# A change to a kernel

A Trainium2 kernel in Tile. Each change is traced through the code before it is run; then its result is given, and at the end why.

## The kernel

This version passes the check below. Parts that the changes do not touch are left out, as marked.

~~~python
from contextlib import ExitStack
import concourse.bass as bass
import concourse.tile as tile
from concourse import mybir
from concourse.bass import ds
from concourse.masks import make_identity
from concourse._compat import with_exitstack
F32 = mybir.dt.float32
BF16 = mybir.dt.bfloat16
I32 = mybir.dt.int32
AF = mybir.ActivationFunctionType
OP = mybir.AluOpType
AX = mybir.AxisListType
DVE = mybir.EngineType.DVE
PSUM = bass.MemoryType.PSUM
DRAM = bass.MemoryType.DRAM
P = 128
# ... lines 18 to 21 left out
TC = 16
CC = P * TC
NL = CC // P
WC = 144
WS = 32
CAP = 32
GS = 5
J = 6
# ... lines 30 to 32 left out
def gnn_kernel(ctx, tc, x, src, dst, ea, ew, W1, b1, W2, b2, fcw, fcrw, attn, loopw, out):
    nc = tc.nc
    N, D = x.shape
    E = src.shape[0]
    assert D == P
    NB = -(-N // P)
    NP = max(N + WC, NB * P)
    tail = N - (NB - 1) * P
    blocks = [(b, P if b < NB - 1 else tail) for b in range(NB)]
    chunks512 = [(c, min(512, N - c)) for c in range(0, N, 512)]
# ... lines 43 to 48 stand in the diff
    G = GP + GS
    F = 5
    NF = G * F + GS
    firsts = [min(max(c * CC * N // E, 0), N - 1) for c in range(NC)]
    lows = [max(f - SLACK, 0) for f in firsts]
    highs = [min(f + SLACK, N - 1) for f in firsts]
    NK = max(min(h + WC - 1, N - 1) // P - l // P + 1 for l, h in zip(lows, highs))
    NK = min(NK, NB)
    blos = [min(l // P, NB - NK) for l in lows]
    const = ctx.enter_context(tc.tile_pool(name="const", bufs=1))
    dram = ctx.enter_context(tc.tile_pool(name="dram", bufs=1, space=DRAM))
    keep = ctx.enter_context(tc.tile_pool(name="keep", bufs=1))
# ... lines 61 to 69 left out
    ident = const.tile([P, P], F32, name="ident")
    make_identity(nc, ident)
    identb = const.tile([P, P], BF16, name="identb")
    nc.vector.tensor_copy(identb, ident)
    WJ = WC + J
    iota_i = const.tile([P, WJ], I32, name="iota_i")
    nc.gpsimd.iota(iota_i, pattern=[[1, WJ]], base=0, channel_multiplier=0)
    iota = const.tile([P, WJ], F32, name="iota")
    nc.vector.tensor_copy(iota, iota_i)
    iotab = const.tile([P, WJ], BF16, name="iotab")
    nc.vector.tensor_copy(iotab, iota_i)
    iota_t = const.tile([P, P, TC], BF16, name="iota_t")
    nc.vector.tensor_copy(iota_t, iota_i[:, :P, None].to_broadcast([P, P, TC]))
    iotap_i = const.tile([P, 2], I32, name="iotap_i")
    nc.gpsimd.iota(iotap_i, pattern=[[0, 2]], base=0, channel_multiplier=1)
    nc.vector.tensor_scalar(iotap_i[:, 1:2], iotap_i[:, 1:2], WS - 1, None, op0=OP.bitwise_and)
    iotap2 = const.tile([P, 2], F32, name="iotap2")
    nc.vector.tensor_copy(iotap2, iotap_i)
    iotap, iotaq = iotap2[:, 0:1], iotap2[:, 1:2]
    trib = const.tile([P, P], BF16, name="trib")
    nc.vector.tensor_scalar(trib, iota[:, :P], iotap, None, op0=OP.is_gt)
# ... lines 91 to 99 stand in the diff
    nc.vector.memset(ones, 1.0)
    eps = const.tile([P, 1], F32, name="eps")
    nc.vector.memset(eps, EPS)
    pad = const.tile([P, 1], F32, name="pad")
    nc.vector.tensor_scalar(pad, iotap, float(crem // TC), None, op0=OP.is_ge)
    vecs = const.tile([5, D], F32, name="vecs")
    nc.scalar.dma_start(vecs[0:1, :], b1[None, :])
    nc.scalar.dma_start(vecs[1:2, :], b2[None, :])
    nc.scalar.dma_start(vecs[2:5, :], attn.rearrange("o (k d) -> (o k) d", k=3))
    w1 = const.tile([P, D], F32, name="w1")
    w2 = const.tile([P, D], F32, name="w2")
    wfT = const.tile([P, D + 2], F32, name="wfT")
    wfrT = const.tile([P, D], F32, name="wfrT")
    wfl = const.tile([P, D], F32, name="wfl")
    ar_row = const.tile([P, D], F32, name="ar_row")
    cols = const.tile([P, 5], F32, name="cols")
    slow_r = const.tile([1, 1], I32, name="slow_r")
    cbase_r = const.tile([1, NC], I32, name="cbase_r")
    dinv = keep.tile([P, NB], F32, name="dinv")
    sdst = keep.tile([P, NC, G], F32, name="sdst")
    swt = keep.tile([P, NC, G], F32, name="swt")
    sidx = keep.tile([P, NC, GS], I32, name="sidx")
    pm = keep.tile([P, NC, TC], BF16, name="pm")
    pg = keep.tile([P, NC, TC], BF16, name="pg")
    dlb = keep.tile([P, NC, TC], BF16, name="dlb")
    rels = keep.tile([P, NC, NL], F32, name="rels")
# ... lines 126 to 136 stand in the diff
        if cut:
            eng.dma_start(to[0:cut, :], body[0:cut, :])
        if cut < CF:
            eng.dma_start(to[cut:CF, :], body[cut:CF, :])
        eng.dma_start(to[CF:NC, 0:crem], of[None, CF * CC : E])
        eng.dma_start(to[CF:NC, crem:CC, None], of[None, E - 1 : E, None].to_broadcast([1, CC - crem, 1]))
    def store_blocks(eng, table, of, b0, n):
        b1_ = min(b0 + n, NB)
        full = min(b1_, NB - 1)
        if full > b0:
            eng.dma_start(table[b0 * P : full * P, :].rearrange("(b p) f -> p b f", p=P), of[:, : full - b0, :])
        if b1_ == NB:
            eng.dma_start(table[(NB - 1) * P : N, :], of[:tail, NB - 1 - b0, :])
    def load_blocks(to, of):
        full = (NB - 1) * P
        nc.scalar.dma_start(to[:, : NB - 1, :], of[0:full, :].rearrange("(b p) f -> p b f", p=P))
        nc.scalar.dma_start(to[:tail, NB - 1, :], of[full:N, :])
    def by_partition(pool, put, cut):
        for t0 in range(0, TC, 8):
            ps = pool.tile([P, 8, 64], F32, name="mm")
            for t in range(8):
                nc.tensor.transpose(ps[:, t, :NC], cut(t0 + t), ident[:NC, :NC])
            put(slice(t0, t0 + 8), ps[:, :, :NC].rearrange("p t c -> p c t"))
    def parts(to, of, eng):
        for k in range(3):
            nc.vector.tensor_copy(to(k), of)
            if k < 2:
                eng.tensor_sub(of, of, to(k))
# ... lines 165 to 168 left out
    def transpose_blocks(pool, to, of):
        for b0 in range(0, NB, 4):
            ps = pool.tile([P, 512], F32, name="mm")
            some = blocks[b0 : b0 + 4]
            for b, nb in some:
                nc.tensor.transpose(ps[:, (b - b0) * P : (b - b0) * P + nb], of[:nb, b, :], ident[:nb, :nb])
            n = sum(nb for _, nb in some)
            nc.scalar.copy(to[:, b0 * P : b0 * P + n], ps[:, :n])
    def invert(deg, pool):
# ... lines 178 to 180 left out
        nc.vector.tensor_scalar(dinv, pos, -1.0, 1.0, op0=OP.mult, op1=OP.add)
# ... lines 182 to 187 left out
        nc.vector.tensor_scalar(fix, fix, -0.5, 1.5, op0=OP.mult, op1=OP.add)
        nc.vector.tensor_mul(dinv, dinv, fix)
        nc.vector.tensor_mul(dinv, dinv, pos)
    def dinv_rows(pool, b0):
        ps = pool.tile([P, 512], F32, name="mm")
        for b, nb in blocks[b0 : b0 + 4]:
            nc.tensor.transpose(ps[:, (b - b0) * P : (b - b0) * P + nb],
                                dinv[:nb, b : b + 1].to_broadcast([nb, P]), ident[:nb, :nb])
        return ps
    def split_hot(hot, of, b0, pool):
        left = pool.tile([P, 4, D], F32, name="low", bufs=2)
        nc.vector.tensor_copy(hot[:, b0 : b0 + 4, 0, :], of)
        nc.gpsimd.tensor_sub(left, of, hot[:, b0 : b0 + 4, 0, :])
        nc.vector.tensor_copy(hot[:, b0 : b0 + 4, 1, :], left)
        nc.gpsimd.tensor_sub(hot[:, b0 : b0 + 4, 2, :], left, hot[:, b0 : b0 + 4, 1, :])
    def table_of(inT, w, table, hot, acc, pool, wp):
        for b0 in range(0, NB, 4):
            some = blocks[b0 : b0 + 4]
            ps = pool.tile([P, 4, D], F32, name="mm")
# ... lines 207 to 215 left out
            ps = pool.tile([P, 512], F32, name="mm")
# ... lines 217 to 224 left out
    def pick(c, mask, hot, table, ps_g, wp):
# ... lines 226 to 235 left out
            got = wp.tile([P, 4, D], F32, name="got", bufs=4)
# ... lines 237 to 246 left out
        nc.vector.tensor_tensor(wm[:, :GP, :], iota[:, None, :WC].to_broadcast([P, GP, WC]),
                                sdst[:, c, :GP, None].to_broadcast([P, GP, WC]), op=OP.is_equal)
        for g in range(GP, G):
            nc.vector.tensor_scalar(wm[:, g, :], iota[:, :WC], sdst[:, c, g : g + 1], swt[:, c, g : g + 1],
                                    op0=OP.is_equal, op1=OP.mult)
        return rows, wm
    def scatter(held, acc, at, ps_w):
        rows, wm = held
        ps = ps_w.tile([P, WC], F32, name="win")
        for g in range(G):
            nc.tensor.matmul(ps, rows[g], wm[:, g, :], start=g == 0, stop=g == G - 1)
        nc.vector.tensor_add(acc[:, ds(at, WC)], acc[:, ds(at, WC)], ps)
# ... lines 259 to 269 left out
    with tc.tile_pool(name="prep", bufs=1) as prep, tc.tile_pool(name="ps_p", bufs=3, space=PSUM) as ps_mm, \
            tc.tile_pool(name="ps_s", bufs=2, space=PSUM) as ps_sm:
        dst_i = prep.tile([NC, CC], I32, name="dst_i")
        src_i = prep.tile([NC, CC], I32, name="src_i")
        ew_f = prep.tile([NC, CC], F32, name="ew_f")
        load_rows(nc.sync, dst_i, dst)
        load_rows(nc.scalar, ew_f, ew)
        load_rows(nc.sync, src_i, src)
        wf = prep.tile([P, D], F32, name="wf")
        wfr = prep.tile([P, D], F32, name="wfr")
        wl = prep.tile([P, D], F32, name="wl")
        for to, of in ((w1, W1), (w2, W2), (wf, fcw), (wfr, fcrw), (wl, loopw)):
            nc.scalar.dma_start(to, of)
        cols_ps = ps_sm.tile([P, 5], F32, name="sm")
        nc.tensor.transpose(cols_ps, vecs, ident[:5, :5])
        nc.vector.tensor_copy(cols, cols_ps)
        dst_f = prep.tile([NC, CC], F32, name="dst_f")
        nc.vector.tensor_copy(dst_f, dst_i)
        src_f = prep.tile([NC, CC], F32, name="src_f")
        nc.gpsimd.tensor_copy(src_f, src_i)
        nc.vector.tensor_tensor(dst_i[:, : CC - 1], dst_f[:, : CC - 1], dst_f[:, 1:], op=OP.is_gt)
        nc.vector.tensor_reduce(odd[:NC, 0:1], dst_i[:, : CC - 1], AX.X, OP.max)
        ends = prep.tile([NC, 2], F32, name="ends")
        nc.vector.tensor_reduce(ends[:, 0:1], dst_f, AX.X, OP.min)
        nc.vector.tensor_reduce(ends[:, 1:2], dst_f, AX.X, OP.max)
        rows_ps = ps_sm.tile([1, 2, P], F32, name="sm")
        for k in range(2):
            nc.tensor.transpose(rows_ps[:, k, :NC], ends[:, k : k + 1], ident[:NC, :NC])
        erow = prep.tile([1, 2, NC], F32, name="erow")
# ... lines 299 to 305 stand in the diff
            nc.gpsimd.memset(lim[:, 1, c : c + 1], float(highs[c]))
            nc.gpsimd.memset(lim[:, 2, c : c + 1], float(blos[c]))
        nc.vector.tensor_tensor(brow, erow[:, 0, :], lim[:, 0, :], op=OP.max)
        nc.vector.tensor_tensor(brow, brow, lim[:, 1, :], op=OP.min)
        nc.vector.tensor_copy(cbase_r, brow)
        nc.vector.tensor_tensor(bad[:, 0, 1:], erow[:, 1, : NC - 1], erow[:, 0, 1:], op=OP.is_gt)
# ... lines 312 to 327 stand in the diff
        bb = prep.tile([P, 2, NC], F32, name="bb")
        nc.vector.tensor_copy(bb, bb_ps)
        def cut_of(rows):
            view = rows.rearrange("c (p t) -> c t p", t=TC)
            return lambda t: view[:, t, :]
        by_partition(ps_mm, lambda t, ps: nc.vector.tensor_tensor(
            relc[:, :, t], ps, bb[:, 0, :, None].to_broadcast([P, NC, 8]), op=OP.subtract), cut_of(dst_f))
        wts = prep.tile([P, NC, TC], F32, name="wts")
        by_partition(ps_mm, lambda t, ps: nc.scalar.copy(wts[:, :, t], ps), cut_of(ew_f))
        pw = prep.tile([P, 1], F32, name="pw")
        nc.vector.tensor_scalar(pw, pad, -1.0, 1.0, op0=OP.mult, op1=OP.add)
        nc.vector.tensor_scalar(wts[:, NC - 1, :], wts[:, NC - 1, :], pw[:, 0:1], None, op0=OP.mult)
        s_i = prep.tile([P, NC, TC], I32, name="s_i")
        by_partition(ps_mm, lambda t, ps: nc.vector.tensor_copy(s_i[:, :, t], ps), cut_of(src_f))
        dl = prep.tile([P, NC, TC], F32, name="dl")
        nc.vector.tensor_tensor(dl, relc, relc[:, :, 0:1].to_broadcast([P, NC, TC]), op=OP.subtract)
        nc.vector.tensor_reduce(odd[:, 5:6], dl.rearrange("p c t -> p (c t)"), AX.X, OP.max)
        nc.vector.tensor_scalar(odd[:, 5:6], odd[:, 5:6], float(J), None, op0=OP.is_ge)
        nc.vector.tensor_copy(dlb, dl)
        nc.vector.tensor_scalar_add(bpj, relc[:, :, 0], float(J))
        v = prep.tile([P, NC, J], F32, name="v")
        eq = prep.tile([P, NC, TC], F32, name="eq")
        for j in range(J):
            nc.vector.scalar_tensor_tensor(eq, dl, float(j), wts, op0=OP.is_equal, op1=OP.mult)
            nc.vector.tensor_reduce(v[:, :, j], eq, AX.X, OP.add)
        parts(lambda k: v3[:, :, :, k], v, nc.vector)
        b_i = prep.tile([P, NC, TC], I32, name="b_i")
        k_i = prep.tile([P, NC, TC], I32, name="k_i")
# ... lines 356 to 363 left out
        nc.vector.tensor_scalar(sub, k_i, 32.0, None, op0=OP.mult)
        p99 = prep.tile([P, 1], F32, name="p99")
        nc.vector.tensor_scalar(p99, pad, NOWHERE, None, op0=OP.mult)
        for to in (blk, grp):
            nc.vector.tensor_scalar(to[:, NC - 1, :], to[:, NC - 1, :], p99[:, 0:1], None, op0=OP.add)
        parts(lambda k: rec[:, :, :, 2 + k], wts, nc.gpsimd)
        d_i = prep.tile([P, NC], I32, name="d_i")
        d_f = prep.tile([P, NC], F32, name="d_f")
        nc.vector.tensor_tensor(d_i, relc[:, :, 0], bb[:, 0, :], op=OP.add)
        nc.vector.tensor_scalar(d_i, d_i, 7, None, op0=OP.arith_shift_right)
        nc.vector.tensor_tensor(d_f, d_i, bb[:, 1, :], op=OP.subtract)
        nc.vector.tensor_tensor(oh5, iota[:, None, :NK].to_broadcast([P, NC, NK]),
                                d_f[:, :, None].to_broadcast([P, NC, NK]), op=OP.is_equal)
        ps = ps_mm.tile([P, 4, D], F32, name="mm")
        nc.tensor.transpose(ps[:, 0, :], wf, ident)
        nc.tensor.transpose(ps[:, 1, :], wfr, ident)
        nc.tensor.matmul(ps[:, 2, :], wf, wl, start=True, stop=True)
        nc.tensor.matmul(ps[:, 3, :], cols[:, 4:5].to_broadcast([P, P]), wfr, start=True, stop=True)
        for k, to in enumerate((wfT[:, :D], wfrT, wfl, ar_row)):
            nc.scalar.copy(to, ps[:, k, :])
        asd_ps = ps_sm.tile([P, 2], F32, name="sm")
# ... lines 385 to 389 left out
    with tc.tile_pool(name="xs0", bufs=1) as xp, tc.tile_pool(name="ps_d", bufs=3, space=PSUM) as ps_mm, \
            tc.tile_pool(name="ps_dw", bufs=2, space=PSUM) as ps_w:
# ... lines 392 to 394 left out
        transpose_blocks(ps_mm, xT, xs0)
        deg3 = xp.tile([3, NP], F32, name="deg3")
        nc.gpsimd.memset(deg3, 0.0)
        for c in range(NC):
# ... lines 399 to 403 left out
            at = cbase_of(c)
# ... lines 405 to 407 left out
        ps = ps_w.tile([P, NB], F32, name="win")
# ... lines 409 to 416 left out
    with tc.tile_pool(name="sort", bufs=2) as sp, tc.tile_pool(name="conv", bufs=2) as wp, \
            tc.tile_pool(name="ps_r", bufs=1, space=PSUM) as ps_r, tc.tile_pool(name="ps_c", bufs=1, space=PSUM) as ps_c, \
            tc.tile_pool(name="ps_g", bufs=3, space=PSUM) as ps_g, tc.tile_pool(name="ps_w", bufs=2, space=PSUM) as ps_w:
# ... lines 420 to 422 left out
        for c0 in range(0, NC, BATCH):
# ... lines 424 to 427 left out
            for c in cs:
# ... lines 429 to 438 left out
                for h in range(2):
                    ks = slice(h * HB, h * HB + HB)
                    full = ps[:, h, : HB * TC].rearrange("p (k t) -> p k t", t=TC)
                    nc.tensor.matmul(full, trib, oh[:, ks, :], start=True, stop=False)
                    nc.tensor.matmul(full[:, :, 8:16], onesb, oh[:, ks, 0:8], start=False, stop=False)
                    for of, m, w in ((a2, 2, 4), (a4, 4, 2), (a8, 8, 1)):
                        to = full.rearrange("p k (b i) -> p k b i", b=m)[:, :, :, w : 2 * w]
# ... lines 446 to 461 left out
            nc.vector.scalar_tensor_tensor(o, blk[:, some, :], NOWHERE, o, op0=OP.is_lt, op1=OP.mult)
            nc.vector.tensor_tensor_scan(k_.rearrange("p c t -> p (c t)"), go_on[:, :n, :].rearrange("p c t -> p (c t)"),
                                         o.rearrange("p c t -> p (c t)"), 0.0, op0=OP.mult, op1=OP.add)
# ... lines 465 to 471 left out
            nc.vector.tensor_tensor(k_, k_, pre[:, 0, :n, None].to_broadcast([P, n, TC]), op=OP.add)
            k_i = sp.tile([P, BATCH, TC], I32, name="k_i")
            m_i = sp.tile([P, BATCH, TC], I32, name="m_i")
# ... lines 475 to 478 left out
            nc.vector.tensor_tensor(t_, m_i[:, :n, :], r_, op=OP.subtract)
            nc.vector.tensor_mul(t_, t_, o)
            nc.vector.tensor_add(pm[:, some, :], r_, t_)
            nc.vector.scalar_tensor_tensor(t_, k_i[:, :n, :], float(GP), grp[:, some, :], op0=OP.add, op1=OP.subtract)
# ... lines 483 to 485 left out
            for c in cs:
                ohm = sp.tile([P, P, TC], BF16, name="ohm")
                nc.vector.tensor_tensor(ohm, iota_t, pm[:, c, None, :].to_broadcast([P, P, TC]), op=OP.is_equal)
                ohg = sp.tile([P, TC, G], BF16, name="ohg")
                nc.vector.tensor_tensor(ohg, iotab[:, None, :G].to_broadcast([P, TC, G]),
                                        pg[:, c, :, None].to_broadcast([P, TC, G]), op=OP.is_equal)
                put = sp.tile([P, TC, NF], BF16, name="put")
                nc.vector.tensor_tensor(put[:, :, : G * F].rearrange("p t (g f) -> p t g f", f=F),
                                        ohg[:, :, :, None].to_broadcast([P, TC, G, F]),
                                        rec[:, c, :, None, :].to_broadcast([P, TC, G, F]), op=OP.mult)
                nc.vector.tensor_tensor(put[:, :, G * F :], ohg[:, :, GP:],
                                        blk[:, c, :, None].to_broadcast([P, TC, GS]), op=OP.mult)
# ... lines 498 to 507 left out
            nc.vector.scalar_tensor_tensor(sidx[:, some, :], slots[:, :n, G * F :], float(P), field[:, :, GP:, 0],
                                           op0=OP.mult, op1=OP.add)
            for c in cs:
                mask = wp.tile([P, GP * P], BF16, name="mask", bufs=3)
                own_r = wp.tile([P, GP * P], BF16, name="own_r", bufs=2)
                for g0 in range(0, GP, 4):
                    m = min(4, GP - g0)
                    ps = ps_g.tile([P, 4, P], F32, name="g")
                    for g in range(m):
                        nc.tensor.matmul(ps[:, g, :], sr[:, c - c0, g0 + g : g0 + g + 1].to_broadcast([P, P]), identb,
                                         start=True, stop=True)
                    nc.scalar.copy(own_r[:, g0 * P : (g0 + m) * P], ps[:, :m, :])
                nc.vector.tensor_scalar(mask, own_r, iotap, None, op0=OP.is_equal)
# ... lines 521 to 523 left out
    with tc.tile_pool(name="ps_e", bufs=3, space=PSUM) as ps_mm:
        scaled(acc1, ps_mm)
    for c, n in chunks512:
        nc.scalar.activation(acc1[:, c : c + n], acc1[:, c : c + n], AF.Relu, bias=cols[:, 0:1])
    leftB = ctx.enter_context(ExitStack())
    acc2 = leftB.enter_context(tc.tile_pool(name="accp2", bufs=1)).tile([P, NP], F32, name="acc2")
    with tc.tile_pool(name="tab2", bufs=2) as wp, tc.tile_pool(name="ps_t", bufs=3, space=PSUM) as ps_mm:
        table_of(acc1, w2, g2, hot, acc2, ps_mm, wp)
    rightA.close()
    with tc.tile_pool(name="conv2", bufs=2) as wp, tc.tile_pool(name="arp", bufs=2) as ap_, \
# ... lines 534 to 548 stand in the diff
            d_k = rp.tile([NC, P], I32, name="d_k")
            nc.vector.tensor_scalar(d_k, dv[:, :, 0], 127, None, op0=OP.bitwise_and)
            nc.vector.tensor_copy(d_b, d_k)
            nc.sync.dma_start(drow[:, :], d_b)
            ds_ = d_f.rearrange("c (s p) -> c s p", p=P)
            off = rp.tile([NC, NL], F32, name="off")
            nc.vector.tensor_copy(off, ds_[:, :, 0])
            yield
            nc.vector.tensor_tensor(ds_, ds_, off[:, :, None].to_broadcast([NC, NL, P]), op=OP.subtract)
            offc = rp.tile([NC, NL], F32, name="offc")
            nc.vector.tensor_tensor(offc, off, off[:, 0:1].to_broadcast([NC, NL]), op=OP.subtract)
            yield
            nc.vector.tensor_reduce(odd[:NC, 2:3], d_f, AX.X, OP.max)
            nc.vector.tensor_scalar(odd[:NC, 2:3], odd[:NC, 2:3], float(WS), None, op0=OP.is_ge)
            yield
            by_partition(ps_mm, lambda t, ps: nc.scalar.copy(rels[:, :, t], ps), lambda t: ds_[:, t, :])
            ps = ps_mm.tile([P, NL // 4, 64], F32, name="mm")
            for s in range(NL):
                q = s % 4
                nc.tensor.matmul(ps[WS * q : WS * q + WS, s // 4, :NC], offc[:, s : s + 1].to_broadcast([NC, WS]),
                                 ident[:NC, :NC], start=True, stop=True)
            nc.vector.tensor_scalar(place, ps[:, :, :NC], iotaq, None, op0=OP.add)
            yield
            s_i = rp.tile([NC, CC], I32, name="s_i", tag="i")
            load_rows(nc.sync, s_i, src)
            s_k = rp.tile([NC, CC], I32, name="s_k")
            nc.vector.tensor_scalar(s_k, s_i, 127, None, op0=OP.bitwise_and)
            yield
            s_b = rp.tile([NC, CC], BF16, name="s_b")
            nc.vector.tensor_copy(s_b, s_k)
            nc.sync.dma_start(srow[:, :], s_b)
            yield
            nc.vector.tensor_scalar(s_i, s_i, 7, None, op0=OP.arith_shift_right)
            yield
            nc.vector.tensor_copy(d_f, s_i)
            by_partition(ps_mm, lambda t, ps: nc.scalar.copy(blks[:, :, t], ps), lambda t: ds_[:, t, :])
        work = row_work()
        def edge_dots(c):
            k = min(NL, -(-(E - c * CC) // P))
            et = ap_.tile([P, NL, D], F32, name="et")
            if c == CF:
                full = crem // P
                nc.vector.memset(et, 0.0)
                if full:
                    nc.sync.dma_start(et[:, :full, :], ea[c * CC : c * CC + full * P, :].rearrange("(s p) f -> p s f", p=P))
                if crem % P:
                    nc.sync.dma_start(et[: crem % P, full, :], ea[c * CC + full * P : E, :])
# ... lines 596 to 602 stand in the diff
            nc.sync.dma_start(mask, masks[c])
            new = pick(c, mask, hot, g2, ps_g, wp)
            if held is not None:
                scatter(held, acc2, cbase_of(c - 1), ps_w)
            held = new
            edge_dots(c)
            next(work, None)
        scatter(held, acc2, cbase_of(NC - 1), ps_w)
        for _ in work:
            pass
    with tc.tile_pool(name="ps_f", bufs=3, space=PSUM) as ps_mm:
        scaled(acc2, ps_mm)
    SG = max(k for k in range(1, P + 1) if E % k == 0)
    with tc.tile_pool(name="slow", bufs=1) as sl, tc.tile_pool(name="ps_o", bufs=2, space=PSUM) as ps_mm:
        nc.vector.tensor_reduce(odd[:, 6:7], spilled, AX.X, OP.max)
        nc.vector.tensor_scalar(odd[:, 6:7], odd[:, 6:7], float(GS * P), None, op0=OP.is_gt)
        nc.vector.tensor_reduce(odd[:, 7:8], odd[:, 0:7], AX.X, OP.max)
        ps = ps_mm.tile([1, P], F32, name="mm")
        nc.tensor.transpose(ps, odd[:, 7:8], ident)
        any_ = sl.tile([1, 1], F32, name="any_")
        nc.vector.tensor_reduce(any_, ps, AX.X, OP.max)
        nc.vector.tensor_copy(slow_r, any_)
        slow = nc.values_load(slow_r[0:1, 0:1], min_val=0, max_val=1, skip_runtime_bounds_check_because=safe)
        def column(of, e, dtype, name):
            t = sl.tile([SG, 1], dtype, name=name)
            nc.sync.dma_start(t, of[ds(e, SG)].rearrange("(e o) -> e o", o=1))
            return t
        def over_edges(table, acc):
            with tc.For_i(0, E, SG) as e:
                d_i = column(dst, e, I32, "d_i")
                w_e = column(ew, e, F32, "w_e")
                if table is None:
                    rows = ones
                else:
                    s_i = column(src, e, I32, "s_i")
# ... lines 638 to 640 left out
                d_f = sl.tile([SG, 1], F32, name="d_f")
                nc.vector.tensor_copy(d_f, d_i)
                with tc.For_i(0, NB * P, P) as at:
                    m = sl.tile([SG, P], F32, name="m")
                    nc.vector.tensor_scalar(m, iota[:SG, :P], d_f[:, 0:1], w_e[:, 0:1], op0=OP.is_equal, op1=OP.mult)
                    ps = ps_mm.tile([P, P], F32, name="mm")
                    nc.tensor.matmul(ps, rows[:SG, :], m, start=True, stop=True)
                    nc.vector.tensor_add(acc[:, ds(at, P)], acc[:, ds(at, P)], ps)
                    nc.vector.tensor_scalar_sub(d_f, d_f, float(P))
        with tc.If(slow > 0):
# ... lines 651 to 654 left out
            ps = ps_mm.tile([P, NB], F32, name="mm")
            for b, nb in blocks:
                nc.tensor.matmul(ps[:nb, b : b + 1], acc2[0:1, b * P : b * P + nb], ones[0:1, 0:1], start=True, stop=True)
# ... lines 658 to 663 left out
            transpose_blocks(ps_mm, acc2, xs1)
            table_of(acc2, w1, g1, None, acc, ps_mm, sl)
            over_edges(g1, acc)
            scaled(acc, ps_mm)
            for c, n in chunks512:
                nc.scalar.activation(acc[:, c : c + n], acc[:, c : c + n], AF.Relu, bias=cols[:, 0:1])
            table_of(acc, w2, g2, None, acc2, ps_mm, sl)
            over_edges(g2, acc2)
            scaled(acc2, ps_mm)
    for c, n in chunks512:
        nc.scalar.activation(acc2[:, c : c + n], acc2[:, c : c + n], AF.Sigmoid, bias=cols[:, 1:2])
    adp = keep.tile([P, 2, 3, NB + 1], BF16, name="adp")
    def own_share(acc, x1T, pool):
        for c, n in chunks512:
            ps = pool.tile([P, 512], F32, name="mm")
# ... lines 679 to 683 left out
    with tc.tile_pool(name="xsp", bufs=1) as xp, tc.tile_pool(name="ps_x1", bufs=4, space=PSUM) as ps_mm:
# ... lines 685 to 688 left out
        for b, nb in blocks:
            ps = ps_mm.tile([P, D], F32, name="mm")
            nc.tensor.transpose(ps[:nb, :], acc2[:, b * P : b * P + nb], ident)
# ... lines 692 to 696 left out
        nc.scalar.activation(rstd, mv[:, :, 1], AF.Sqrt, bias=eps)
        nc.vector.reciprocal(rstd, rstd)
        for b, nb in blocks:
            nc.vector.tensor_scalar(xs[:nb, b, :], xs[:nb, b, :], mv[:nb, b, 0:1], rstd[:nb, b : b + 1],
                                    op0=OP.subtract, op1=OP.mult)
        store_blocks(nc.scalar, x1d, xs, 0, NB)
        x1T = xp.tile([P, NP], F32, name="x1T")
        transpose_blocks(ps_mm, x1T, xs)
        asd = xp.tile([P, NB, 2], F32, name="asd")
        nc.vector.memset(asd, 0.0)
        for b0 in range(0, NB, 2):
# ... lines 708 to 710 left out
            ps = ps_mm.tile([P, 2, D + 2], F32, name="mm")
# ... lines 712 to 717 left out
                store_blocks(nc.sync, zd, st, b4, 4)
                if b4 < BP:
                    split_hot(hot, st, b4, xp)
        nc.sync.dma_start(asd_d[:, :].rearrange("(b p) k -> p b k", p=P), asd)
        nc.vector.memset(adp, 0.0)
        parts(lambda k: adp[:, :, k, :NB], asd.rearrange("p b k -> p k b"), nc.vector)
        own_share(sum_x, x1T, ps_mm)
    leftB.close()
# ... lines 726 to 732 stand in the diff
                ps = ps_l.tile([P, 3, NB], F32, name="l")
                nc.tensor.matmul(ps, wide[:, P + j : 2 * P + j], adp[:, 1, :, :NB], start=True, stop=j == 0)
                if j:
                    nc.tensor.matmul(ps, wide[:, j : P + j], adp[:, 1, :, 1:], start=False, stop=True)
                nc.scalar.copy(a_d[:, :, j, :], ps)
            dk = ar_.tile([P, NC * P], BF16, name="dk")
            nc.scalar.dma_start(dk, drow.rearrange("(o c) p -> o (c p)", o=1).to_broadcast([P, NC * P]))
            nc.vector.tensor_scalar(dk, dk, iotap, None, op0=OP.is_equal)
            near = ar_.tile([P, NC, J], F32, name="near")
            for c0 in range(0, NC, 16):
# ... lines 743 to 748 left out
                got = ar_.tile([P, 16, J, NK], F32, name="got")
                nc.vector.tensor_tensor(got[:, :n], ps[:, :n], oh5[:, c0 : c0 + n, None, :].to_broadcast([P, n, J, NK]),
                                        op=OP.mult)
                nc.vector.tensor_reduce(near[:, c0 : c0 + n, :], got[:, :n], AX.X, OP.add)
            one = ar_.tile([P, NC, TC], F32, name="one")
            for j in range(J):
                to = one if j else adg
                nc.vector.scalar_tensor_tensor(to, dlb, float(j), near[:, :, j : j + 1].to_broadcast([P, NC, TC]),
                                               op0=OP.is_equal, op1=OP.mult)
# ... lines 758 to 769 stand in the diff
                view = ps[:, :, : 8 * NB].rearrange("p h (s b) -> p h s b", b=NB)
                for s in range(NL):
                    for k in range(3):
                        nc.tensor.matmul(view[:, s // 8, s % 8, :], mk[:, s * P : (s + 1) * P], adp[:, 0, k, :NB],
# ... lines 774 to 812 stand in the diff
                for k in range(2):
# ... lines 814 to 845 stand in the diff
            tc.tile_pool(name="ps_r3", bufs=1, space=PSUM) as ps_r, tc.tile_pool(name="ps_p3", bufs=1, space=PSUM) as ps_p, \
            tc.tile_pool(name="ps_c3", bufs=1, space=PSUM) as ps_c:
        def shares(c):
            ohm = mp.tile([P, P, TC], BF16, name="ohm", bufs=1)
            nc.vector.tensor_tensor(ohm, iota_t, pm[:, c, None, :].to_broadcast([P, P, TC]), op=OP.is_equal)
            ohg = mp.tile([P, TC, G], BF16, name="ohg", bufs=1)
            nc.vector.tensor_tensor(ohg, iotab[:, None, :G].to_broadcast([P, TC, G]),
                                    pg[:, c, :, None].to_broadcast([P, TC, G]), op=OP.is_equal)
            put = mp.tile([P, TC, G, 3], BF16, name="put")
            nc.vector.tensor_tensor(put, ohg[:, :, :, None].to_broadcast([P, TC, G, 3]),
                                    al3[:, c, :, None, :].to_broadcast([P, TC, G, 3]), op=OP.mult)
# ... lines 857 to 859 left out
            nc.vector.tensor_reduce(swt[:, c, :], ps, AX.X, OP.add)
        def edge_part(c):
            k = min(NL, -(-(E - c * CC) // P))
            et = mp.tile([P, NL, D], F32, name="et")
            full = k if c < CF else crem // P
            if full:
                nc.sync.dma_start(et[:, :full, :], ea[c * CC : c * CC + full * P, :].rearrange("(s p) f -> p s f", p=P))
            if full < k:
                nc.sync.dma_start(et[: crem % P, full, :], ea[c * CC + full * P : E, :])
# ... lines 869 to 875 stand in the diff
            ps = ps_r.tile([P, NL // 4, D], F32, name="r")
            for s in range(k):
                p = P if s < full else crem % P
                q = WS * (s % 4)
                nc.tensor.matmul(ps[q : q + WS, s // 4, :], ms[:p, s, :], et[:p, s, :], start=True, stop=True)
            sw = mp.tile([P, NL // 4, D], F32, name="sw")
            ng, rest = divmod(k, 4)
            if ng:
                nc.scalar.copy(sw[:, :ng, :], ps[:, :ng, :])
            if rest:
                nc.scalar.copy(sw[: WS * rest, ng, :], ps[: WS * rest, ng, :])
            ps = ps_p.tile([P, WC], F32, name="p")
            sizes = [P] * ng + ([WS * rest] if rest else [])
            for g, p in enumerate(sizes):
# ... lines 890 to 892 left out
        for c in range(NC):
# ... lines 894 to 901 left out
            at = cbase_of(c)
            nc.vector.tensor_add(sum_r[:, ds(at, WC)], sum_r[:, ds(at, WC)], ps)
        scatter(held, sum_x, cbase_of(NC - 1), ps_w)
    hotp.close()
    with tc.tile_pool(name="slow2", bufs=1) as sl, tc.tile_pool(name="ps_y", bufs=1, space=PSUM) as ps_mm, \
            tc.tile_pool(name="ps_y2", bufs=1, space=PSUM) as ps_m2:
        with tc.If(slow > 0):
            col = sl.tile([P, NB], F32, name="col")
            den = sl.tile([P, NP], F32, name="den")
            def scores(e, with_max):
                d_i = sl.tile([SG, 1], I32, name="d_i")
                s_i = sl.tile([SG, 1], I32, name="s_i")
                nc.sync.dma_start(d_i, dst[ds(e, SG)].rearrange("(e o) -> e o", o=1))
                nc.sync.dma_start(s_i, src[ds(e, SG)].rearrange("(e o) -> e o", o=1))
                two = sl.tile([SG, 2, 2], F32, name="two")
                for k, i in enumerate((s_i, d_i)):
# ... lines 918 to 924 left out
                nc.vector.tensor_reduce(sc, pr, AX.X, OP.add)
                nc.vector.tensor_add(sc, sc, two[:, 0, 0:1])
                nc.vector.tensor_add(sc, sc, two[:, 1, 1:2])
                nc.vector.scalar_tensor_tensor(sc, sc, SLOPE, sc, op0=OP.mult, op1=OP.max)
                d_f = sl.tile([SG, 1], F32, name="d_f")
                nc.vector.tensor_copy(d_f, d_i)
                if not with_max:
                    return d_f, None, er, sc
# ... lines 933 to 940 left out
                return d_f, zr, er, sc
            nc.vector.memset(col, FLOOR)
            with tc.For_i(0, E, SG) as e:
                d_f, _, _, sc = scores(e, False)
# ... lines 945 to 949 left out
                    ps = ps_mm.tile([P, SG], F32, name="mm")
# ... lines 951 to 959 left out
            with tc.For_i(0, E, SG) as e:
                d_f, zr, er, sc = scores(e, True)
# ... lines 962 to 979 left out
    with tc.tile_pool(name="fin", bufs=1) as fp, tc.tile_pool(name="ps_z", bufs=4, space=PSUM) as ps_mm:
# ... lines 981 to 986 left out
            agg = ps_mm.tile([P, D], F32, name="mm")
# ... lines 988 to 1018 left out
~~~

## The check

Each version is built for the chip and then run in the instruction-level simulator with its race detector on. The run must end, and the outputs must be finite and agree with the reference within bounds. A version can fail by a data race, a semaphore race, a deadlock, NaN or inf, wrong values, a read of memory that it has not written, or a refusal by the build. The simulator fills memory that was never written with NaN and refuses most reads of bytes that still belong to an earlier tile. Tile gives a tile its slot at its first write; tiles of one tag take their slots in the order in which the code first writes them, while other ready work may be reordered; a deadlock over slots is found when the kernel is built.

## Change 1, to the kernel above

~~~diff
--- before.py
+++ after.py
@@ -43,6 +43,8 @@
     CF, crem = divmod(E, CC)
     assert crem % TC == 0 and 0 < crem
     NC = CF + 1
+    HC = CC // 2
+    assert 2 <= NC <= 64 and HC < crem
     GP = N // P // 4
     BP = 4 * GP
     HB = BP // 2
@@ -91,9 +93,14 @@
     wide = const.tile([P, 2 * P + J], BF16, name="wide")
     nc.vector.memset(wide, 0.0)
     nc.vector.tensor_copy(wide[:, P : 2 * P], ident)
-    shift = const.tile([P, P + 2], F32, name="shift")
-    nc.vector.memset(shift, 0.0)
-    nc.vector.tensor_copy(shift[:, 1 : P + 1], ident)
+    before = const.tile([P, P], F32, name="before")
+    behind = const.tile([P, P], F32, name="behind")
+    for to in (before, behind):
+        nc.gpsimd.memset(to, 0.0)
+    nc.gpsimd.tensor_copy(before[:, 64 : 64 + NC], ident[:, 0:NC])
+    nc.gpsimd.tensor_copy(before[:, 1:NC], ident[:, 64 : 63 + NC])
+    nc.gpsimd.tensor_copy(behind[:, 0:NC], ident[:, 64 : 64 + NC])
+    nc.gpsimd.tensor_copy(behind[:, 64 : 63 + NC], ident[:, 1:NC])
     onesb = const.tile([P, P], BF16, name="onesb")
     nc.vector.memset(onesb, 1.0)
     ones = const.tile([P, P], F32, name="ones")
@@ -126,11 +133,13 @@
     place = keep.tile([P, NL // 4, NC], F32, name="place")
     oh5 = keep.tile([P, NC, NK], BF16, name="oh5")
     blks = keep.tile([P, NC, NL], BF16, name="blks")
-    asr = keep.tile([P, NC, NL], F32, name="asr")
+    asr = keep.tile([P, NL // 2, 2, 64], F32, name="asr")
+    asc = asr.rearrange("p s h c -> p c h s")
     cont = keep.tile([P, 2], F32, name="cont")
-    same = keep.tile([NC, CC], BF16, name="same")
+    same = keep.tile([P, HC], BF16, name="same")
     odd = keep.tile([P, 8], F32, name="odd")
     nc.vector.memset(odd, 0.0)
+    nc.gpsimd.memset(asr[:, :, :, NC:], 0.0)
     def load_rows(eng, to, of):
         cut = CF // 16 * 16
         body = of[0 : CF * CC].rearrange("(s c) -> s c", c=CC)
@@ -299,7 +308,7 @@
         nc.vector.tensor_copy(erow, rows_ps[:, :, :NC])
         lim = prep.tile([1, 3, NC], F32, name="lim")
         brow = prep.tile([1, NC], F32, name="brow")
-        bad = prep.tile([1, 4, NC], F32, name="bad")
+        bad = prep.tile([1, 3, NC], F32, name="bad")
         nc.vector.memset(bad, 0.0)
         for c in range(NC):
             nc.gpsimd.memset(lim[:, 0, c : c + 1], float(lows[c]))
@@ -312,16 +321,7 @@
         nc.vector.tensor_tensor(bad[:, 1, :], brow, erow[:, 0, :], op=OP.not_equal)
         nc.vector.tensor_sub(bad[:, 2, :], erow[:, 1, :], brow)
         nc.vector.tensor_scalar(bad[:, 2, :], bad[:, 2, :], float(WC), None, op0=OP.is_ge)
-        nc.vector.tensor_tensor(bad[:, 3, :], erow[:, 1, :], erow[:, 0, :], op=OP.is_equal)
         nc.vector.tensor_reduce(odd[0:1, 1:2], bad.rearrange("o k c -> o (k c)"), AX.X, OP.max)
-        crow = prep.tile([1, 2, NC], F32, name="crow")
-        nc.vector.memset(crow, 0.0)
-        nc.vector.tensor_tensor(crow[:, 0, 1:], erow[:, 1, : NC - 1], erow[:, 0, 1:], op=OP.is_equal)
-        nc.vector.tensor_copy(crow[:, 1, : NC - 1], crow[:, 0, 1:])
-        c_ps = ps_sm.tile([P, 2], F32, name="sm")
-        for k in range(2):
-            nc.tensor.matmul(c_ps[:NC, k : k + 1], crow[:, k, :], ones[0:1, 0:1], start=True, stop=True)
-        nc.vector.tensor_copy(cont[:NC, :], c_ps[:NC, :])
         bb_ps = ps_sm.tile([P, 2, NC], F32, name="sm")
         nc.tensor.matmul(bb_ps[:, 0, :], ones[0:1, :], brow, start=True, stop=True)
         nc.tensor.matmul(bb_ps[:, 1, :], ones[0:1, :], lim[:, 2, :], start=True, stop=True)
@@ -534,15 +534,42 @@
             tc.tile_pool(name="rows2", bufs=1) as rp, \
             tc.tile_pool(name="ps_g2", bufs=5, space=PSUM) as ps_g, \
             tc.tile_pool(name="ps_w2", bufs=2, space=PSUM) as ps_w, tc.tile_pool(name="ps_m2", bufs=1, space=PSUM) as ps_mm:
+        none = rp.tile([P, 1], BF16, name="none")
         def row_work():
+            h_i = rp.tile([P, HC], I32, name="h_i")
+            nc.gpsimd.memset(h_i, 0)
+            body = dst[0 : CF * CC].rearrange("(s h c) -> h s c", h=2, c=HC)
+            for h in range(2):
+                nc.sync.dma_start(h_i[64 * h : 64 * h + CF, :], body[h])
+            nc.sync.dma_start(h_i[CF:NC, :], dst[None, CF * CC : CF * CC + HC])
+            nc.sync.dma_start(h_i[64 + CF : 64 + NC, 0 : crem - HC], dst[None, CF * CC + HC : E])
+            nc.sync.dma_start(h_i[64 + CF : 64 + NC, crem - HC : HC, None],
+                              dst[None, E - 1 : E, None].to_broadcast([1, CC - crem, 1]))
             d_i = rp.tile([NC, CC], I32, name="d_i", tag="i")
             load_rows(nc.sync, d_i, dst)
+            yield
+            h_f = rp.tile([P, HC], F32, name="h_f")
+            nc.vector.tensor_copy(h_f, h_i)
+            nc.vector.tensor_tensor(same[:, 1:], h_f[:, 1:], h_f[:, : HC - 1], op=OP.is_equal)
+            ps = ps_mm.tile([P, 4], F32, name="mm")
+            for k, (way, of) in enumerate(((before, h_f[:, HC - 1 :]), (behind, h_f[:, 0:1]))):
+                nc.tensor.matmul(ps[:, k : k + 1], way, of, start=True, stop=True)
+                nc.tensor.matmul(ps[:, 2 + k : 3 + k], way, ones[:, 0:1], start=True, stop=True)
+            near = rp.tile([P, 4], F32, name="near")
+            nc.vector.tensor_copy(near, ps)
+            nc.vector.scalar_tensor_tensor(near[:, 0:2], near[:, 2:4], 1.0, near[:, 0:2], op0=OP.subtract, op1=OP.add)
+            nc.vector.tensor_tensor(cont[:, 0:1], near[:, 0:1], h_f[:, 0:1], op=OP.is_equal)
+            nc.vector.tensor_tensor(cont[:, 1:2], near[:, 1:2], h_f[:, HC - 1 :], op=OP.is_equal)
+            nc.vector.tensor_copy(same[:, 0:1], cont[:, 0:1])
+            nc.vector.memset(near, 0.0)
+            nc.vector.tensor_copy(none, near[:, 0:1])
+            nc.sync.dma_start(same[64 + CF : 64 + NC, crem - HC : crem - HC + 1], none[0:1, 0:1])
+            for h in range(2):
+                at = slice(64 * h, 64 * h + NC)
+                nc.vector.tensor_tensor(odd[at, 3:4], h_f[at, 0:1], h_f[at, HC - 1 :], op=OP.is_equal)
+            yield
             d_f = rp.tile([NC, CC], F32, name="d_f")
             nc.vector.tensor_copy(d_f, d_i)
-            yield
-            nc.vector.memset(same[:, 0:1], 0.0)
-            nc.vector.tensor_tensor(same[:, 1:], d_f[:, 1:], d_f[:, : CC - 1], op=OP.is_equal)
-            nc.sync.dma_start(same[CF:NC, crem : crem + 1], same[0:1, 0:1])
             yield
             d_b = rp.tile([NC, P], BF16, name="d_b")
             dv = d_i.rearrange("c (p t) -> c p t", t=TC)
@@ -596,7 +623,7 @@
             else:
                 nc.sync.dma_start(et, ea[c * CC : (c + 1) * CC, :].rearrange("(s p) f -> p s f", p=P))
             nc.vector.tensor_mul(et, et, ar_row[:, None, :].to_broadcast([P, NL, D]))
-            nc.vector.tensor_reduce(asr[:, c, :], et, AX.X, OP.add)
+            nc.vector.tensor_reduce(asc[:, c], et.rearrange("p (h s) f -> p h s f", h=2), AX.X, OP.add)
         held = None
         for c in range(NC):
             mask = wp.tile([P, GP * P], BF16, name="mask", bufs=3)
@@ -726,7 +753,9 @@
     sum_r = ctx.enter_context(tc.tile_pool(name="sumr", bufs=1, side="right")).tile([P, NP], F32, name="sum_r")
     nc.gpsimd.memset(sum_r, 0.0)
     with tc.tile_pool(name="adp_", bufs=1) as adpool:
-        adg = adpool.tile([P, NC, TC], F32, name="adg")
+        adg_ = adpool.tile([P, 64, TC], F32, name="adg")
+        nc.gpsimd.memset(adg_[:, NC:, :], 0.0)
+        adg = adg_[:, :NC, :]
         with tc.tile_pool(name="adr", bufs=1) as ar_, tc.tile_pool(name="ps_l", bufs=3, space=PSUM) as ps_l:
             a_d = ar_.tile([P, 3, J, NB], BF16, name="a_d")
             for j in range(J):
@@ -758,12 +787,13 @@
                 if j:
                     nc.vector.tensor_add(adg, adg, one)
         with tc.tile_pool(name="look", bufs=2) as lp, tc.tile_pool(name="ps_k", bufs=3, space=PSUM) as ps_k:
+            found = lp.tile([P, NC, NL], F32, name="found", bufs=1)
             for c in range(NC):
                 rk = lp.tile([P, CC], BF16, name="rk", bufs=3)
                 nc.sync.dma_start(rk, srow[c : c + 1, :].to_broadcast([P, CC]))
-                ohb = lp.tile([P, NL, NB], BF16, name="ohb")
-                nc.vector.tensor_tensor(ohb, iotab[:, None, :NB].to_broadcast([P, NL, NB]),
-                                        blks[:, c, :, None].to_broadcast([P, NL, NB]), op=OP.is_equal)
+                ohb = lp.tile([P, NB, NL], BF16, name="ohb")
+                nc.vector.tensor_tensor(ohb, iota_t[:, :NB, :], blks[:, c, None, :].to_broadcast([P, NB, NL]),
+                                        op=OP.is_equal)
                 mk = lp.tile([P, CC], BF16, name="mk")
                 nc.vector.tensor_scalar(mk, rk, iotap, None, op0=OP.is_equal)
                 ps = ps_k.tile([P, 2, 512], F32, name="k")
@@ -774,39 +804,39 @@
                                          start=k == 0, stop=k == 2)
                 sel = lp.tile([P, NL, NB], F32, name="sel")
                 nc.scalar.copy(sel.rearrange("p (h s) b -> p h s b", h=2), view)
-                nc.gpsimd.tensor_mul(sel, sel, ohb)
-                one = lp.tile([P, NL], F32, name="one")
-                nc.vector.tensor_reduce(one, sel, AX.X, OP.add)
-                nc.vector.tensor_add(asr[:, c, :], asr[:, c, :], one)
+                nc.gpsimd.tensor_mul(sel, sel, ohb.rearrange("p b s -> p s b"))
+                nc.vector.tensor_reduce(found[:, c, :], sel, AX.X, OP.add)
+            for h in range(2):
+                nc.vector.tensor_add(asc[:, :NC, h], asc[:, :NC, h], found[:, :, h * NL // 2 : (h + 1) * NL // 2])
         al3 = keep.tile([P, NC, TC, 3], BF16, name="al3")
         with tc.tile_pool(name="soft", bufs=1) as so, tc.tile_pool(name="ps_q", bufs=4, space=PSUM) as ps_q, \
                 tc.tile_pool(name="ps_h", bufs=1, space=PSUM) as ps_h:
-            e = so.tile([NC, CC], F32, name="e")
-            for s0 in range(0, NL, 4):
-                ps = ps_q.tile([NC, 4, P], F32, name="mm")
+            e = so.tile([P, HC], F32, name="e")
+            for s0 in range(0, NL // 2, 4):
+                ps = ps_q.tile([P, 4, P], F32, name="mm")
                 for s in range(4):
-                    nc.tensor.transpose(ps[:, s, :], asr[:, :, s0 + s], ident)
+                    nc.tensor.transpose(ps[:, s, :], asr[:, s0 + s].rearrange("p h c -> p (h c)"), ident)
                 nc.scalar.copy(e[:, s0 * P : (s0 + 4) * P], ps)
-            ev = e.rearrange("c (p t) -> c t p", t=TC)
-            for t0 in range(0, TC, 4):
-                ps = ps_q.tile([NC, 4, P], F32, name="mm")
-                for t in range(4):
-                    nc.tensor.transpose(ps[:, t, :], adg[:, :, t0 + t], ident)
-                nc.vector.tensor_add(ev[:, t0 : t0 + 4, :], ev[:, t0 : t0 + 4, :], ps)
+            ev = e.rearrange("r (p t) -> r t p", t=TC)
+            for t0 in range(0, TC, 8):
+                ps = ps_q.tile([P, 8, 64], F32, name="mm")
+                for t in range(8):
+                    for h in (0, 64):
+                        nc.tensor.matmul(ps[h : h + 64, t, :], adg_[:, :, t0 + t], ident[:, h : h + 64], start=True, stop=True)
+                nc.vector.tensor_add(ev[:, t0 : t0 + 8, :], ev[:, t0 : t0 + 8, :], ps)
             nc.vector.scalar_tensor_tensor(e, e, SLOPE, e, op0=OP.mult, op1=OP.max)
-            sm = so.tile([NC, 6], F32, name="sm")
-            last = so.tile([NC, CC], BF16, name="last")
-            nc.vector.tensor_scalar(last[:, : CC - 1], same[:, 1:], -1.0, 1.0, op0=OP.mult, op1=OP.add)
-            nc.vector.tensor_scalar(last[:, CC - 1 :], cont[:NC, 1:2], -1.0, 1.0, op0=OP.mult, op1=OP.add)
-            go = so.tile([NC, CC], BF16, name="go")
+            sm = so.tile([P, 6], F32, name="sm")
+            last = so.tile([P, HC], BF16, name="last")
+            nc.vector.tensor_scalar(last[:, : HC - 1], same[:, 1:], -1.0, 1.0, op0=OP.mult, op1=OP.add)
+            nc.vector.tensor_scalar(last[:, HC - 1 :], cont[:, 1:2], -1.0, 1.0, op0=OP.mult, op1=OP.add)
+            go = so.tile([P, HC], BF16, name="go")
             nc.vector.tensor_scalar(go, last, -1.0, 1.0, op0=OP.mult, op1=OP.add)
-            nc.vector.tensor_copy(same[:, 0:1], cont[:NC, 0:1])
-            part = so.tile([NC, CC], F32, name="part")
-            full = so.tile([NC, CC], F32, name="full")
-            bias = so.tile([NC, CC], F32, name="bias")
-            def moved(to, of, up):
-                ps = ps_h.tile([NC, 1], F32, name="h")
-                nc.tensor.matmul(ps, shift[:NC, 2 : NC + 2] if up else shift[:NC, 0:NC], of, start=True, stop=True)
+            part = so.tile([P, HC], F32, name="part")
+            full = so.tile([P, HC], F32, name="full")
+            bias = so.tile([P, HC], F32, name="bias")
+            def moved(to, of, way):
+                ps = ps_h.tile([P, 1], F32, name="h")
+                nc.tensor.matmul(ps, way, of, start=True, stop=True)
                 nc.vector.tensor_copy(to, ps)
             def spread(of):
                 nc.vector.tensor_tensor(of, of, last, op=OP.mult)
@@ -814,32 +844,34 @@
                     nc.vector.tensor_tensor_scan(full[:, ::-1], go[:, ::-1], of[:, ::-1], sm[:, 2:3] if k else 0.0,
                                                  op0=OP.mult, op1=OP.add)
                     if k == 0:
-                        moved(sm[:, 2:3], full[:, 0:1], True)
+                        moved(sm[:, 2:3], full[:, 0:1], behind)
             nc.vector.tensor_scalar(bias, same, 1.0, BIG, op0=OP.subtract, op1=OP.mult)
             nc.vector.tensor_tensor_scan(part, bias, e, -BIG, op0=OP.add, op1=OP.max)
-            moved(sm[:, 0:1], part[:, CC - 1 :], False)
+            moved(sm[:, 0:1], part[:, HC - 1 :], before)
             nc.vector.tensor_tensor_scan(part, bias, e, sm[:, 0:1], op0=OP.add, op1=OP.max)
             spread(part)
             nc.vector.tensor_sub(e, e, full)
             nc.scalar.activation(e, e, AF.Exp)
             nc.vector.tensor_tensor_scan(part, same, e, 0.0, op0=OP.mult, op1=OP.add)
-            moved(sm[:, 1:2], part[:, CC - 1 :], False)
+            moved(sm[:, 1:2], part[:, HC - 1 :], before)
             nc.vector.tensor_tensor_scan(part, same, e, sm[:, 1:2], op0=OP.mult, op1=OP.add)
             spread(part)
+            nc.vector.tensor_scalar_max(full, full, 1.0)
             nc.vector.reciprocal(full, full)
             nc.vector.tensor_mul(e, e, full)
             al = so.tile([P, NC, TC], F32, name="al")
             for t0 in range(0, TC, 8):
                 ps = ps_q.tile([P, 8, 64], F32, name="mm")
                 for t in range(8):
-                    nc.tensor.transpose(ps[:, t, :NC], ev[:, t0 + t, :], ident[:NC, :NC])
+                    for h in (0, 64):
+                        nc.tensor.matmul(ps[h : h + 64, t, :NC], ev[:, t0 + t, :], ident[:, h : h + NC], start=True, stop=True)
                 nc.scalar.copy(al[:, :, t0 : t0 + 8], ps[:, :, :NC].rearrange("p t c -> p c t"))
-            es = e.rearrange("c (s p) -> c s p", p=P)
-            for t0 in range(0, NL, 8):
-                ps = ps_q.tile([P, 8, 64], F32, name="mm")
-                for t in range(8):
-                    nc.tensor.transpose(ps[:, t, :NC], es[:, t0 + t, :], ident[:NC, :NC])
-                nc.vector.tensor_copy(asr[:, :, t0 : t0 + 8], ps[:, :, :NC].rearrange("p t c -> p c t"))
+            es = e.rearrange("r (s p) -> r s p", p=P)
+            for t0 in range(0, NL // 2, 4):
+                ps = ps_q.tile([P, 4, 2, 64], F32, name="mm")
+                for t in range(4):
+                    nc.tensor.transpose(ps[:, t].rearrange("p h c -> p (h c)"), es[:, t0 + t, :], ident)
+                nc.vector.tensor_copy(asr[:, t0 : t0 + 4], ps)
             parts(lambda k: al3[:, :, :, k], al, nc.vector)
     with tc.tile_pool(name="conv3", bufs=2) as wp, tc.tile_pool(name="mov", bufs=2) as mp, \
             tc.tile_pool(name="ps_g3", bufs=4, space=PSUM) as ps_g, tc.tile_pool(name="ps_w3", bufs=1, space=PSUM) as ps_w, \
@@ -869,7 +901,8 @@
             ms = mp.tile([P, NL, WS], F32, name="ms")
             nc.vector.tensor_tensor(ms, iota[:, None, :WS].to_broadcast([P, NL, WS]),
                                     rels[:, c, :, None].to_broadcast([P, NL, WS]), op=OP.is_equal)
-            nc.vector.tensor_mul(ms, ms, asr[:, c, :, None].to_broadcast([P, NL, WS]))
+            msh = ms.rearrange("p (h s) w -> p h s w", h=2)
+            nc.vector.tensor_mul(msh, msh, asc[:, c, :, :, None].to_broadcast([P, 2, NL // 2, WS]))
             pl = mp.tile([P, NL // 4, WC], F32, name="pl")
             nc.vector.tensor_tensor(pl, iota[:, None, :WC].to_broadcast([P, NL // 4, WC]),
                                     place[:, :, c : c + 1].to_broadcast([P, NL // 4, WC]), op=OP.is_equal)
~~~

### Trace

1. The diff, hunk by hunk:
   - Constants: `HC = CC // 2` = 1024, with asserts `2 <= NC <= 64 and HC < crem`.
   - `shift` becomes `before` and `behind`, [P, P] F32, built on gpsimd.
   - `asr` becomes [P, 8, 2, 64] with view `asc`; `same` becomes [P, 1024]; the columns from NC on are zeroed.
   - Prep loses `crow`, `c_ps`, row 3 of `bad`, and the write of `cont`.
   - `row_work` gains `h_i`, `h_f`, `near`, `none`, a `ps_mm` tile of tag "mm", and writes of `same`, `cont` and `odd[at, 3:4]`.
   - `edge_dots` reduces into `asc[:, c]`.
   - `adg_` gets 64 columns, with `adg` as its first NC.
   - The look phase gets a transposed `ohb` and a `found` tile.
   - The soft phase runs on 128 half rows, with column-tile matmuls, `before`/`behind`, and `tensor_scalar_max`.
   - `edge_part` multiplies `msh` by `asc`.

2. Do the two shift matrices send values the right way? A matmul gives out[m] = sum over k of way[k, m]·of[k]. `before[:, 64 : 64 + NC]` = `ident[:, 0:NC]` gives row 64+c the value of row c. `before[:, 1:NC]` = `ident[:, 64 : 63 + NC]` gives row c the value of row 64+c-1. Row 0 gets nothing. `behind` sends 64+c to c and c+1 to 64+c, and row 64+NC-1 gets nothing. All ranges end at or below 128 for NC ≤ 64. The gpsimd copies stay within a partition.

3. Who writes all of `h_i`? The gpsimd memset zeroes 128 rows. `body[h]` is [CF, 1024] at rows 64h to 64h+CF-1. Row CF takes 1024 edges, inside E because HC < crem. Row 64+CF takes crem-1024 edges, then CC-crem copies of the last one: 1024-(crem-1024) = 2048-crem, so the row is full. Unused rows hold 0, so no NaN enters the matmuls. The value of E is not printed; the assert on crem rests on it and nothing printed contradicts it.

4. `near` and `cont`: four matmuls write four columns of one bank, each with `start=True, stop=True`. The Trainium skill's PSUM page says that such a start clears written-bits and not data, and no column is accumulated later, so all four survive. Column 2+k is 1 where a neighbour exists and 0 elsewhere. `near[:, 2:4]` minus 1 plus `near[:, 0:2]` gives the neighbour's dst, or -1 where there is none. Row 0 compares -1 with dst ≥ 0 and gets 0; unused rows compare -1 with 0 and get 0. The in-place form has equal addresses on output and in1. `near` is cleared only after both compares, and Tile orders that write after the reads.

5. `same`: columns 1 onward come from `h_f`, column 0 from `cont`. Is the padding cut off? `none` is first written by a copy of a zero, then DMAed to row 64+CF, column crem-1024 ≥ 1. It follows the vector writes of `same` through Tile's tracking, and the readers in the soft phase come later. `none` is declared outside the generator, but its first write stands before its read.

6. Does losing row 3 of `bad` leave a run over three rows undetected? Such a run fills a whole half row, so `h_f[at, 0:1]` equals `h_f[at, HC - 1 :]` and odd column 3 becomes 1. For h=1 the start partition is 64 for both inputs and the output, and NC ≤ 64 partitions fit. `odd[:, 0:7]` is reduced later, after the work is drained. Whether left-out lines also use column 3 cannot be seen; every printed use has another column. The removed `c_ps` was one of several "sm" tiles, and its reader went with it.

7. Layout of `asr`: position s in a chunk is h·8+s'. The reduction input [P, 2, 8, 128] gives [P, 2, 8], matching `asc[:, c]`. `asr[:, s0 + s]` viewed as (h c) is 128 adjacent elements, row 64h+c. For s'=0, 3, 7 the destination columns start at 0, 384, 896: the edge's place in its half. Columns from NC on were zeroed at the start, so the transpose reads written bytes.

8. Look phase: `iota_t[:, b, s]` is b, and TC = NL = 16, so `ohb[b, s]` is blks == b. The gpsimd multiply reads it rearranged to [P, s, b], all in SBUF. `found[:, c, :]` is written for every c before the adds; h=0 takes 0:8 and h=1 takes 8:16, [P, NC, 8] on both sides.

9. adg into `e`: the edge index is 16p+t. For h=64, out[c, j] = `adg_[64+j, c, t]` lands in row 64+c, column 16j+t. That is the second half, as wanted. Outputs start at partitions 0 or 64 with M=64 and K=128, so these are column tiles, not row tiles; the skill's PSUM page allows column tiles in one bank. Each ps is 8·64·4 = 2048 bytes, one bank. Columns of `adg_` from NC on were memset, and j=0 writes the rest.

10. Scans: unused rows have e=0, same=1 after column 0 and last=1 only at the end. Their maximum is 0, exp is 1 and the sum is 1024, all finite. Row 0's carry is 0, but `same[0, 0]`=0 adds -BIG, so e wins the maximum. A run from row c into 64+c: `before` carries the running maximum, the end lies in 64+c, and `behind` returns full[:, 0] for the second backward scan. A run from 64+c into c+1 is handled likewise. Does `tensor_scalar_max` with 1.0 alter a real sum? Each run holds its maximum, whose exp is 1, so the sum is at least 1 up to rounding and the clamp changes nothing that matters.

11. The way back: out[j, c] at partition h+j is e[h+c, 16j+t], which is al[p, c, t]. Only :NC is read from ps, and it is written on all 128 partitions. The `es` transposes give [p, (h c)], copied to `asr[:, t0 : t0 + 4]` with the same [P, 4, 2, 64]; t0 = 0 and 4 cover eight. In `edge_part`, `msh` is [P, 2, 8, 32] and the broadcast has three free dims, in the order of ms.

12. Space: `h_i` and `h_f` add 8 KiB per partition to rows2 while `same` gives back 2 KiB; the total cannot be formed from the printed lines. PSUM pools keep their counts: ps_q 4 banks, ps_h 1. "mm" in ps_m2 has one slot, and the added tile's only reader is the copy to `near`, so the next first write can proceed.

13. Weighing: no fault followed from the printed lines. The riskiest new access is the full-width transpose of `asr` together with the 64-wide matmul of `adg_`, closed by the memsets from NC on. What remains open is SBUF space in conv2, the value of crem, and left-out users of odd column 3. A pass is forecast.

Verdict before the run: it passes the check (chance of passing: 82 in 100).

### Result

The version passed the check. It also gave the right result on a Trainium2 chip.

## Why change 1 passed

A near version was refused by the build:

~~~text
AssertionError: matmul: the stationary operand (lhsT) lowers to [[1024, 128], [8, 2], [16, 64]], which must be a [K, M] pattern with exactly one free dimension (got 3 dims including the partition dim); slice or rearrange lhsT so its free dims merge (the compiler back end: "RHS AP can only have one free dimension")
  line 1046, in kernel: gnn_kernel(tc, *args, out)
  line 817, in gnn_kernel: nc.tensor.transpose(ps[:, s, :], by_slice[:, s0 + s], ident)
~~~

From that version to this one (the hunks that bear on the fault; 2 others are left out):

~~~diff
--- before.py
+++ after.py
@@ -134,10 +134,11 @@
     oh5 = keep.tile([P, NC, NK], BF16, name="oh5")
     blks = keep.tile([P, NC, NL], BF16, name="blks")
-    asr = keep.tile([P, 64, NL], F32, name="asr")
+    asr = keep.tile([P, NL // 2, 2, 64], F32, name="asr")
+    asc = asr.rearrange("p s h c -> p c h s")
     cont = keep.tile([P, 2], F32, name="cont")
     same = keep.tile([P, HC], BF16, name="same")
     odd = keep.tile([P, 8], F32, name="odd")
     nc.vector.memset(odd, 0.0)
-    nc.gpsimd.memset(asr[:, NC:, :], 0.0)
+    nc.gpsimd.memset(asr[:, :, :, NC:], 0.0)
     def load_rows(eng, to, of):
         cut = CF // 16 * 16
@@ -806,14 +807,14 @@
                 nc.gpsimd.tensor_mul(sel, sel, ohb.rearrange("p b s -> p s b"))
                 nc.vector.tensor_reduce(found[:, c, :], sel, AX.X, OP.add)
-            nc.vector.tensor_add(asr[:, :NC, :], asr[:, :NC, :], found)
+            for h in range(2):
+                nc.vector.tensor_add(asc[:, :NC, h], asc[:, :NC, h], found[:, :, h * NL // 2 : (h + 1) * NL // 2])
         al3 = keep.tile([P, NC, TC, 3], BF16, name="al3")
         with tc.tile_pool(name="soft", bufs=1) as so, tc.tile_pool(name="ps_q", bufs=4, space=PSUM) as ps_q, \
                 tc.tile_pool(name="ps_h", bufs=1, space=PSUM) as ps_h:
             e = so.tile([P, HC], F32, name="e")
-            by_slice = asr.rearrange("p c (h s) -> p s h c", h=2)
             for s0 in range(0, NL // 2, 4):
                 ps = ps_q.tile([P, 4, P], F32, name="mm")
                 for s in range(4):
-                    nc.tensor.transpose(ps[:, s, :], by_slice[:, s0 + s], ident)
+                    nc.tensor.transpose(ps[:, s, :], asr[:, s0 + s].rearrange("p h c -> p (h c)"), ident)
                 nc.scalar.copy(e[:, s0 * P : (s0 + 4) * P], ps)
             ev = e.rearrange("r (p t) -> r t p", t=TC)
@@ -856,4 +857,5 @@
             nc.vector.tensor_tensor_scan(part, same, e, sm[:, 1:2], op0=OP.mult, op1=OP.add)
             spread(part)
+            nc.vector.tensor_scalar_max(full, full, 1.0)
             nc.vector.reciprocal(full, full)
             nc.vector.tensor_mul(e, e, full)
@@ -870,5 +872,5 @@
                 for t in range(4):
                     nc.tensor.transpose(ps[:, t].rearrange("p h c -> p (h c)"), es[:, t0 + t, :], ident)
-                nc.vector.tensor_copy(by_slice[:, t0 : t0 + 4], ps)
+                nc.vector.tensor_copy(asr[:, t0 : t0 + 4], ps)
             parts(lambda k: al3[:, :, :, k], al, nc.vector)
     with tc.tile_pool(name="conv3", bufs=2) as wp, tc.tile_pool(name="mov", bufs=2) as mp, \
~~~

The place most easily broken is the stationary operand of the score transpose. `asr` is now [P, 8, 2, 64], so `asr[:, s0 + s]` is two groups of 64 adjacent elements. The step between the groups is 64, equal to 1 × 64, so `.rearrange("p h c -> p (h c)")` merges them into one free dimension of 128.

The near version kept `asr` as [P, 64, NL] and passed `by_slice[:, s0 + s]`. The message prints that operand as [[1024, 128], [8, 2], [16, 64]]. Its outer step is 8, while a merge would need 16 × 64 = 1024, so two free dimensions remained and the build refused. The deciding rule, one free dimension for lhsT, comes from the message.

The other changed stationary operands keep the rule: `adg_[:, :, t0 + t]` and `ev[:, t0 + t, :]` each have one free dimension with step 16, and `es[:, t0 + t, :]` and the whole [P, P] tiles `before` and `behind` are contiguous.

The values then hold because the memset from NC on fills the columns that the full-width transpose also reads, and because every printed reader and writer, through `asc` or through `asr` itself, keeps position 8h+s' of chunk c at `asr[:, s', h, c]`, which the transpose puts on row 64h+c. The near diff also adds `tensor_scalar_max`; its separate effect was not run.

The trace in hindsight. The forecast was right. Step 7 decided it with "128 adjacent elements", the fact that lets the free dimensions merge. It used this for values and did not test it against the stationary-operand rule, and step 13 names the memsets as the closing line, which cover unwritten bytes but not operand shape.

Step 6 is false in "every printed use has another column": the reduction over `odd[:, 0:7]` reads column 3. The other printed writes of parts of `odd` go to columns 0, 1, 2, 5, 6 and 7.

The other recounted numbers hold: 2048 bytes for the bank, 8 KiB added by `h_i` and `h_f`, 2 KiB returned by `same`. The pass settles SBUF space and the assert on `crem` for the tested shape. Left-out users of column 3 remain unseen, though the outputs agreed.

To carry over. When a transpose or matmul is widened by packing two dimensions into the stationary operand, check that the outer step equals the inner step times the inner count in the buffer's real layout, as well as that every packed column is written.
